# A change to a kernel

A Trainium2 kernel in raw Bass. Each change is traced through the code before it is run; then its result is given, and at the end why.

## The inputs

The reference program's inputs, by name, type and shape:

~~~text
x: float32 [2, 1024, 2048]
ctx_4096: float32 [2, 2048, 2048]
g_xattn: float32 [1]
g_ffn: float32 [1]
L0_xattn_x1_scale: float32 [1]
L0_xattn_x1_zp: float32 [1]
L0_xattn_x2_scale: float32 [1]
L0_xattn_x2_zp: float32 [1]
L0_ffn_A: float32 [4, 16, 2048]
L0_ffn_B: float32 [4, 2048, 16]
L0_ffn_Wr: float32 [4, 2048]
~~~

## The kernel

This version passes the check below. Parts that the changes do not touch are left out, as marked.

~~~python
from contextlib import ExitStack
import concourse.bass as bass
import concourse.mybir as mybir
ALU = mybir.AluOpType
ACT = mybir.ActivationFunctionType
AX = mybir.AxisListType
F32 = mybir.dt.float32
F32R = mybir.dt.float32r
BF16 = mybir.dt.bfloat16
F16 = mybir.dt.float16
I32 = mybir.dt.int32
U8 = mybir.dt.uint8
P = 128
BANK = 512
HALF = 1024
ROUND = 1.5 * 2.0 ** 23
QMAX = 255.0
EPS = 1e-5
BYTE_BASE = 1024.0
LORA_SCALE = 4.0
E, R = 4, 16
ER = E * R
J = ER + E
RING = 5
FIRST = 4
STEADY = 9
UNITS = 17
EXPONENT = 0x7F800000
TWICE_BIAS = float(0x7F000000)
def build(nc, x, ctx_in, params, lora_a, lora_b, out):
    B, M, D = x.shape
    K, N = ctx_in.shape[1:]
    KT, NB = K // P, N // BANK
    TILES = B * M // P
    PER_B = M // P
    LAST = TILES - 1
    HK = HALF // P
    assert (D, N, KT, NB, 2 * ER) == (2 * HALF, D, 16, 4, P)
    x_rows = x.rearrange("b m d -> (b m) d")
    out_rows = out.rearrange("b m d -> (b m) d")
    ctx_pairs = ctx_in.rearrange("b (j p two) n -> (b j) two p n", p=P, two=2)
    with ExitStack() as stack:
        def sb(name, shape, dt):
            return stack.enter_context(nc.sbuf_tensor(name, shape, dt))
        def sem(name):
            return stack.enter_context(nc.semaphore(name))
        q2 = sb("q2", [P, B, KT, N], F16)
        xr = sb("xr", [P, RING, D], F32)
        q1T = sb("q1T", [P, FIRST, KT, P], F16)
        lora_bT = sb("lora_bT", [P, N], F32R)
        a_parts = sb("a_parts", [P, KT, 2, J], F16)
        work0 = sb("work0", [P, HALF], F32)
        c_code = sb("c_code", [P, 2, HALF], F16)
        x_byte = sb("x_byte", [P, D], U8)
        h_parts = sb("h_parts", [P, 2, D], F16)
        hT = sb("hT", [P, 2, HK, P], F16)
        ident_h = sb("ident_h", [P, P], F16)
        ident_f = sb("ident_f", [P, P], F32)
        scales = sb("scales", [P, 2, J], F32)
        mids = sb("mids", [P, J], F32)
        gated = sb("gated", [P, 2, ER], F32)
        gT_hi = sb("gT_hi", [P, P], F32R)
        gT_lo = sb("gT_lo", [P, P], F32R)
        rest_part = sb("rest_part", [P, 3, 2], BF16)
        rest_any = sb("rest_any", [P, 1], I32)
        SMALL = 340
        small_tile = sb("small_tile", [P, SMALL], F32)
        used = [0]
        def small(*dims):
            n, first = 1, used[0]
            for d in dims:
                n *= d
            used[0] += n
            assert used[0] <= SMALL
            view = small_tile[:, first:first + n]
            if len(dims) == 2:
                return view.rearrange("p (a b) -> p a b", b=dims[1])
            if len(dims) == 3:
                return view.rearrange("p (a b c) -> p a b c", b=dims[1], c=dims[2])
            return view
        par = small(6)
        inv_s = small(2)
        centre = small(2)
        neg_centre = small(2)
        low_centre = small(1)
        rest = small(2)
        rest_tmp = small(2)
        rest_flag = small(2)
        gates_raw = small(2)
        gain = small(2)
        half_neg = small(1)
        x_stats = small(NB, 6)
        x_mv = small(2)
        x_var = small(1)
        x_rstd = small(1)
        q_scale = small(2)
        q_neg = small(1)
        h_stats = small(2, NB, 6)
        h_mv = small(2, 2)
        h_var = small(1)
        h_rstd = small(2)
        h_bias = small(2)
        before = small(E, E)
        beats = small(E, 2, E)
        rank = small(E)
        neg_top = small(1)
        expd = small(E)
        kept = small(E, R)
        kept_sum = small(1)
        kept_inv = small(1)
        a_amax = small(J)
        a_max = small(1)
        a_pow = small(1)
        a_inv = small(1)
        def bank(name):
            return stack.enter_context(nc.psum_tensor(name, [P, BANK], F32))
        h_hi, h_lo = h_parts[:, 0, :], h_parts[:, 1, :]
        ps_main = [bank("ps_main0"), bank("ps_main1")]
        ps_turn = [bank("ps_turn0"), bank("ps_turn1")]
        ps_mid = bank("ps_mid")
        ps_gate = bank("ps_gate")
        ps_delta = [bank("ps_delta0"), bank("ps_delta1")]
        first_banks = [ps_turn, [ps_mid, ps_gate], ps_delta, ps_main]
        def product_bank(b, n):
            return first_banks[b][n % 2] if b < FIRST else ps_main[n % 2]
        def parts_done(b, n):
            if b >= FIRST:
                return NB * b + n + 1
            return 2 * b + n + 1 + (2 * FIRST - 2 if n >= 2 else 0)
        def place(i):
            return (0, i % KT, i // KT) if i < 2 * KT else (1, (i - 2 * KT) // 2, i % 2)
        late_unit = (8, 9, 10, 11, 12, 13, 14, 15, 16, 13, 14, 15, 14, 15, 15, 16)
        unit_of = [i % KT for i in range(3 * KT)] + list(late_unit)
        def unit_turn(i):
            had = [j for j in range(i) if unit_of[j] == unit_of[i]]
            return (had[-1] if had else None), len(had)
        par_loaded, a_loaded, b_loaded = sem("par_loaded"), sem("a_loaded"), sem("b_loaded")
        x_loaded = [[sem(f"x_loaded{r}{h}") for h in range(2)] for r in range(RING)]
        row_loaded = [sem(f"row_loaded{s}") for s in range(UNITS)]
        out_stored = [sem(f"out_stored{r}") for r in range(RING)]
        ident_zero, ident_ready, masks_ready = sem("ident_zero"), sem("ident_ready"), sem("masks_ready")
        par_step, consts_ready, tanh_done = sem("par_step"), sem("consts_ready"), sem("tanh_done")
        a_turned, a_step, a_scale_ready = sem("a_turned"), sem("a_step"), sem("a_scale_ready")
        a_part_step, a_ready, b_step, b_ready = sem("a_part_step"), sem("a_ready"), sem("b_step"), sem("b_ready")
        row_scaled, row_coded = sem("row_scaled"), sem("row_coded")
        x_stats_done, x_mv_ready, x_var_ready, x_rstd_ready = sem("x_stats_done"), sem("x_mv_ready"), sem("x_var_ready"), sem("x_rstd_ready")
        q_step, q_scale_ready, x_scaled = sem("q_step"), sem("q_scale_ready"), sem("x_scaled")
        q1_turned, q1T_first, q1T_ready = sem("q1_turned"), sem("q1T_first"), sem("q1T_ready")
        main_done, x1_ready = sem("main_done"), sem("x1_ready")
        h_stats_done, h_mv_ready, h_var_ready, h_rstd_ready = sem("h_stats_done"), sem("h_mv_ready"), sem("h_var_ready"), sem("h_rstd_ready")
        h_bias_ready, h2_ready, h_hi_ready, h_lo_ready = sem("h_bias_ready"), sem("h2_ready"), sem("h_hi_ready"), sem("h_lo_ready")
        hi_turned, hiT_ready = sem("hi_turned"), sem("hiT_ready")
        lo_turned, loT_ready = sem("lo_turned"), [sem("loT_ready0"), sem("loT_ready1")]
        hi_used, lo_used, mids_read, mids_scaled = sem("hi_used"), sem("lo_used"), sem("mids_read"), sem("mids_scaled")
        gate_step, top_ready, exp_done = sem("gate_step"), sem("top_ready"), sem("exp_done")
        gated_ready, gate_turned, gT_step, gT_ready = sem("gated_ready"), sem("gate_turned"), sem("gT_step"), sem("gT_ready")
        dve_waited, base_ready = sem("dve_waited"), sem("base_ready")
        delta_done, out_ready = sem("delta_done"), sem("out_ready")
        block = stack.enter_context(nc.Block())
        def wait(eng, s, value):
            if value > 0:
                eng.wait_ge(s, value)
        def batch(b):
            return b // PER_B
        def cols(n):
            return slice(n * BANK, (n + 1) * BANK)
        def half(h):
            return slice(h * HALF, (h + 1) * HALF)
        def as16(ps, dt):
            return ps[:, :].bitcast(dt)
        def turn_bank(b):
            return first_banks[b][0] if b < FIRST else ps_gate
        def q1T_of(b):
            return q1T[:, b if b < FIRST else 2 * (b % 2), :, :]
        def wait_q1T(eng, b):
            eng.wait_ge(q1T_first if b < 2 else q1T_ready, b + 1 if b < 2 else b - 1)
        staged = q2[:, 1, :, :].bitcast(F32)
        spare_unit = q1T[:, 3, :, :].rearrange("p k m -> p (k m)").bitcast(F32)
        work = [work0[:, :], q1T[:, 1, :, :].rearrange("p k m -> p (k m)").bitcast(F32)]
        c_byte = c_code[:, :, :].rearrange("p s n -> p (s n)").bitcast(U8).rearrange("p (s n two) -> p s n two", s=2, two=2)[:, :, :, 0]
        x_pair = x_byte[:, :].bitcast(F16)
        a_raw = xr[:, RING - 1, 0:KT * J]
        b_raw = h_parts[:, :, :].rearrange("p c n -> p (c n)").bitcast(F32)
        def stage(i):
            return spare_unit if unit_of[i] == UNITS - 1 else staged[:, unit_of[i], :]
        @block.sync
        def _(sp):
            def load_x(b, h):
                if b == RING - 1:
                    sp.wait_ge(a_ready, 1)
                wait(sp, out_stored[b % RING], 32 * (b // RING))
                sp.dma_start(xr[:, b % RING, half(h)], x_rows[bass.ts(b, P), half(h)]).then_inc(x_loaded[b % RING][h], 16)
            def load_row(i):
                batch_of, k, h = place(i)
                before_it, _ = unit_turn(i)
                if before_it is not None:
                    sp.wait_ge(row_scaled, before_it + 1)
                elif unit_of[i] == UNITS - 1:
                    sp.wait_ge(main_done, parts_done(3, 3))
                sp.dma_start(stage(i), ctx_pairs[(KT * batch_of + k) // 2, k % 2, :, half(h)]).then_inc(row_loaded[unit_of[i]], 16)
            def load_a():
                sp.dma_start(a_raw, lora_a).then_inc(a_loaded, 16)
            def load_b():
                sp.dma_start(b_raw, lora_b).then_inc(b_loaded, 16)
            def store(b, h):
                sp.wait_ge(out_ready, NB * b + 2 * h + 2)
                sp.dma_start(out_rows[bass.ts(b, P), half(h)], xr[:, b % RING, half(h)]).then_inc(out_stored[b % RING], 16)
            sp.dma_start(par[:, :], params.unsqueeze(0).to_broadcast([P, 6])).then_inc(par_loaded, 16)
            load_x(0, 0)
            load_x(0, 1)
# ... lines 211 to 286 left out
                sp.dma_start(out_rows[bass.ts(LAST, P), cols(n)], xr[:, LAST % RING, cols(n)]).then_inc(out_stored[LAST % RING], 16)
            for r in range(RING):
                sp.wait_ge(out_stored[r], 32 * len(range(r, TILES, RING)) + (32 if r == LAST % RING else 0))
        @block.gpsimd
        def _(pool):
            nc.gpsimd.memset(c_code[:, :, :], BYTE_BASE).then_inc(base_ready, 1)
            nc.gpsimd.memset(half_neg[:, :], -0.5).then_inc(masks_ready, 1)
            nc.gpsimd.memset(ident_h[:, :], 0.0).then_inc(ident_zero, 1)
            nc.gpsimd.memset(ident_f[:, :], 0.0).then_inc(ident_zero, 1)
            nc.gpsimd.memset(before[:, :, :], 1.0).then_inc(ident_zero, 1)
            pool.wait_ge(ident_zero, 3)
            for m in (ident_h, ident_f):
                nc.gpsimd.affine_select(out=m[:, :], in_=m[:, :], compare_op=ALU.not_equal, fill=1.0, base=0,
                                        pattern=[[-1, P]], channel_multiplier=1).then_inc(ident_ready, 1)
            nc.gpsimd.affine_select(out=before[:, :, :], in_=before[:, :, :], compare_op=ALU.is_gt, fill=0.0, base=0,
                                    pattern=[[1, E], [-1, E]], channel_multiplier=0).then_inc(masks_ready, 1)
            pool.wait_ge(masks_ready, 2)
            def power_x(b):
                pool.wait_ge(x_var_ready, b + 1)
                nc.gpsimd.tensor_tensor(x_rstd[:, :], x_var[:, :], half_neg[:, :], ALU.pow).then_inc(x_rstd_ready, 1)
            def power_h(b):
                pool.wait_ge(h_var_ready, b + 1)
                wait(pool, h2_ready, 2 * (b - 1))
                nc.gpsimd.tensor_tensor(h_rstd[:, b % 2:b % 2 + 1], h_var[:, :], half_neg[:, :], ALU.pow).then_inc(h_rstd_ready, 1)
            def low_part(b, h):
                pool.wait_ge(h2_ready, 2 * b + h + 1)
                pool.wait_ge(h_hi_ready, b + 1)
                wait(pool, lo_turned, 2 * (b - 1) + h + 1)
                nc.gpsimd.tensor_tensor(h_lo[:, half(h)], work[h], h_hi[:, half(h)], ALU.subtract).then_inc(h_lo_ready, 1)
            def split_a():
                a_view = a_raw.rearrange("p (k j) -> p k j", j=J)
                pool.wait_ge(a_loaded, 16)
                pool.wait_ge(a_scale_ready, 1)
                nc.gpsimd.tensor_tensor(a_view, a_view, scales[:, 1, :].unsqueeze(1).to_broadcast([P, KT, J]), ALU.mult).then_inc(a_part_step, 1)
                pool.wait_ge(a_part_step, 1)
                nc.gpsimd.tensor_copy(a_parts[:, :, 0, :], a_view).then_inc(a_part_step, 1)
                pool.wait_ge(a_part_step, 2)
                nc.gpsimd.tensor_tensor(a_parts[:, :, 1, :], a_view, a_parts[:, :, 0, :], ALU.subtract).then_inc(a_ready, 1)
            for b in range(0, 4):
                power_x(b)
            split_a()
            power_x(4)
            power_h(0)
            for b in range(1, 4):
                power_h(b)
                low_part(b - 1, 0)
                low_part(b - 1, 1)
            low_part(3, 0)
            low_part(3, 1)
            power_x(5)
            for b in range(6, 8):
                power_h(b - 2)
                low_part(b - 2, 0)
                power_x(b)
                low_part(b - 2, 1)
            power_h(6)
            power_x(8)
# ... lines 344 to 355 left out
            power_h(LAST)
        @block.scalar
        def _(act):
            act.wait_ge(par_loaded, 16)
            nc.scalar.activation(gates_raw[:, :], par[:, 4:6], ACT.Tanh).then_inc(tanh_done, 1)
            act.wait_ge(consts_ready, 1)
            act.wait_ge(base_ready, 1)
            def scale_row(i):
                act.wait_ge(row_loaded[unit_of[i]], 16 * (unit_turn(i)[1] + 1))
                wait(act, row_coded, i - 1)
                nc.scalar.activation(c_byte[:, i % 2, :], stage(i), ACT.Identity,
                                     bias=par[:, 3:4], scale=inv_s[:, 1:2]).then_inc(row_scaled, 1)
            def scale_x(b):
                act.wait_ge(q_scale_ready, b + 1)
                wait(act, q1_turned, b)
                nc.scalar.activation(x_byte[:, :], xr[:, b % RING, :], ACT.Identity,
                                     bias=q_scale[:, 1:2], scale=q_scale[:, 0:1]).then_inc(x_scaled, 1)
            def copy_q1T(b):
                act.wait_ge(q1_turned, b + 1)
                if b >= FIRST:
                    last_user = {FIRST: 0, FIRST + 1: 2}.get(b, b - 2)
                    act.wait_ge(main_done, parts_done(last_user, NB - 1))
                nc.scalar.activation(q1T_of(b).rearrange("p (j two) m -> p j two m", two=2),
                                     as16(turn_bank(b), U8).rearrange("p (j m two) -> p j two m", m=P, two=2),
                                     ACT.Identity, bias=neg_centre[:, 0:1], scale=1.0).then_inc(q1T_ready, 1)
            def high_part(b):
                act.wait_ge(h_bias_ready, b + 1)
                wait(act, hi_turned, 2 * b)
                wait(act, h_lo_ready, 2 * b)
                if b == 0:
                    act.wait_ge(b_ready, 1)
                nc.scalar.activation(h_hi[:, :], xr[:, b % RING, :], ACT.Identity,
                                     bias=h_bias[:, b % 2:b % 2 + 1], scale=h_rstd[:, b % 2:b % 2 + 1]).then_inc(h_hi_ready, 1)
            def normal_half(b, h):
                if b == 0 and h == 1:
                    act.wait_ge(main_done, parts_done(1, NB - 1))
                nc.scalar.activation(work[h], xr[:, b % RING, half(h)], ACT.Identity,
                                     bias=h_bias[:, b % 2:b % 2 + 1], scale=h_rstd[:, b % 2:b % 2 + 1]).then_inc(h2_ready, 1)
            def copy_hiT(b, h):
                act.wait_ge(hi_turned, 2 * b + h + 1)
                wait(act, lo_used, 2 * (b - 1) + h + 1)
                nc.scalar.copy(hT[:, h, :, :], as16(ps_turn[h], F16).rearrange("p (k m) -> p k m", m=P)).then_inc(hiT_ready, 1)
            def copy_loT(b):
                act.wait_ge(lo_turned, 2 * b + 1)
                act.wait_ge(hi_used, 2 * b + 1)
                nc.scalar.copy(hT[:, 0, :, :], as16(ps_turn[0], F16).rearrange("p (k m) -> p k m", m=P)).then_inc(loT_ready[0], 1)
            def gate_exp(b):
                act.wait_ge(top_ready, b + 1)
                nc.scalar.activation(expd[:, :], mids[:, ER:J], ACT.Exp, bias=neg_top[:, :], scale=1.0).then_inc(exp_done, 1)
            scale_row(0)
            scale_row(1)
            scale_x(0)
            scale_row(2)
            scale_row(3)
            scale_row(4)
            scale_x(1)
            scale_row(5)
# ... lines 413 to 536 left out
        def _(pe):
# ... lines 538 to 540 left out
            def turn_q1(b, gates):
                pe.wait_ge(x_scaled, b + 1)
                if b == FIRST:
                    pe.wait_ge(x1_ready, parts_done(1, 3))
                if b > FIRST:
                    wait_q1T(pe, b - 1)
                wait(pe, gT_ready, gates)
                for j in range(HK):
                    mm = pe.transpose(as16(turn_bank(b), F16)[:, j * P:(j + 1) * P], x_pair[:, j * P:(j + 1) * P], ident_h[:, :])
                mm.then_inc(q1_turned, 1)
            def rests(b, n, acc):
                r1 = [rest_part[:, c, 0:1].to_broadcast([P, P]) for c in range(3)]
                r2 = [rest_part[:, c, 1:2].to_broadcast([P, BANK]) for c in range(3)]
                with pe.Fori(0, KT) as k:
                    for c in range(3):
                        pe.matmul(acc[:, :], r1[c], q2[:, batch(b), k, cols(n)], start=False, stop=False)
                        pe.matmul(acc[:, :], q1T_of(b)[:, k, :], r2[c], start=False, stop=False)
                        for c2 in range(3):
                            pe.matmul(acc[:, :], r1[c], r2[c2], start=False, stop=False)
            def product(b, n, k, general):
                if general and k == KT - 1:
                    rests(b, n, product_bank(b, n))
                mm = pe.matmul(product_bank(b, n)[:, :], q1T_of(b)[:, k, :], q2[:, batch(b), k, cols(n)],
                               start=(k == 0), stop=(k == KT - 1))
                if k == KT - 1:
                    mm.then_inc(main_done, 1)
            def rows(b, h, first, end, general):
                if first == 0:
                    wait_q1T(pe, b)
                    if h == 1:
                        pe.wait_ge(x1_ready, parts_done(b, 1))
                    elif b == FIRST - 1:
                        pe.wait_ge(a_scale_ready, 1)
                for k in range(first, end):
                    pe.wait_ge(row_coded, h * KT + k + 1)
                    for n in (2 * h, 2 * h + 1):
                        product(b, n, k, general)
            def main(b, n, general, first=0, end=KT):
                if first == 0:
                    pe.wait_ge(x1_ready, parts_done(b, n - 2) if n >= 2 else parts_done(b - 1, n + 2))
                    if n == 0:
                        wait_q1T(pe, b)
                for k in range(first, end):
                    if b == PER_B and n % 2 == 0:
                        pe.wait_ge(row_coded, 2 * KT + 2 * k + n // 2 + 1)
                    product(b, n, k, general)
            def turn_hi(b, h):
                pe.wait_ge(h_hi_ready, b + 1)
                if b == 0:
                    pe.wait_ge(x1_ready, parts_done(0, 2 + h))
                wait(pe, loT_ready[h], b)
                for k in range(HK):
                    mm = pe.transpose(as16(ps_turn[h], F16)[:, k * P:(k + 1) * P], h_hi[:, (h * HK + k) * P:(h * HK + k + 1) * P], ident_h[:, :])
                mm.then_inc(hi_turned, 1)
            def turn_lo(b, h):
                pe.wait_ge(h_lo_ready, 2 * b + h + 1)
                pe.wait_ge(hiT_ready, 2 * b + h + 1)
                for k in range(HK):
                    mm = pe.transpose(as16(ps_turn[h], F16)[:, k * P:(k + 1) * P], h_lo[:, (h * HK + k) * P:(h * HK + k + 1) * P], ident_h[:, :])
                mm.then_inc(lo_turned, 1)
            def mid_hi(b, h):
                pe.wait_ge(hiT_ready, 2 * b + h + 1)
                if h == 0:
                    wait(pe, mids_read, b)
                    if b == 0:
                        pe.wait_ge(x1_ready, parts_done(1, 2))
                        pe.wait_ge(a_ready, 1)
                for k in range(HK):
                    kk = h * HK + k
                    mm = pe.matmul(ps_mid[:, 0:2 * J], hT[:, h, k, :], a_parts[:, kk, :, :].rearrange("p c j -> p (c j)"),
                                   start=(kk == 0), stop=False)
                mm.then_inc(hi_used, 1)
            def mid_lo(b, h):
                pe.wait_ge(loT_ready[h], b + 1)
                for k in range(HK):
                    kk = h * HK + k
                    mm = pe.matmul(ps_mid[:, J:2 * J], hT[:, h, k, :], a_parts[:, kk, 0, :], start=False, stop=(kk == KT - 1))
                mm.then_inc(lo_used, 1)
            def turn_gate(b, q1):
                pe.wait_ge(gated_ready, b + 1)
                if b == 0:
                    pe.wait_ge(x1_ready, parts_done(1, 3))
                if q1 > FIRST:
                    wait_q1T(pe, q1 - 1)
                wait(pe, gT_ready, b)
                pe.transpose(ps_gate[:, 0:P], gated[:, :, :].rearrange("p d j -> p (d j)"), ident_f[:, :]).then_inc(gate_turned, 1)
            def delta(b, n):
                pe.wait_ge(gT_step, b + 1)
                if b == 0 and n < 2:
                    pe.wait_ge(x1_ready, parts_done(2, 2 + n))
                    pe.wait_ge(b_ready, 1)
                wait(pe, out_ready, NB * b + n - 1)
                pe.matmul(ps_delta[n % 2][:, :], gT_hi[:, :], lora_bT[:, cols(n)], start=True, stop=False)
                pe.wait_ge(gT_ready, b + 1)
                pe.matmul(ps_delta[n % 2][:, :], gT_lo[:, :], lora_bT[:, cols(n)], start=False, stop=True).then_inc(delta_done, 1)
# ... lines 636 to 648 left out
            def scales_of_a():
                pe.wait_ge(a_step, 1)
                pe.transpose(ps_main[1][0:J, 0:P], a_amax[:, :], ident_f[:, :]).then_inc(a_turned, 1)
            def spread_scales():
                pe.wait_ge(a_step, 4)
                pe.matmul(ps_main[1][:, P:P + J], a_pow[0:J, :].to_broadcast([J, P]), ident_f[0:J, 0:J], start=True, stop=True)
                pe.matmul(ps_main[1][:, P + J:P + 2 * J], a_inv[0:J, :].to_broadcast([J, P]), ident_f[0:J, 0:J], start=True,
                          stop=True).then_inc(a_turned, 1)
            def program(general):
# ... lines 658 to 957 left out
        GATE_STEPS = 7
        @block.vector
        def _(dve):
            def parameters():
                dve.wait_ge(par_loaded, 16)
                nc.vector.reciprocal(inv_s[:, :], par[:, 0:2]).then_inc(par_step, 1)
                nc.vector.tensor_scalar(centre[:, :], par[:, 2:4], 0.0, QMAX, ALU.max, ALU.min).then_inc(par_step, 1)
                dve.wait_ge(par_step, 2)
                nc.vector.tensor_scalar(centre[:, :], centre[:, :], ROUND, -ROUND, ALU.add, ALU.add).then_inc(par_step, 1)
                dve.wait_ge(par_step, 3)
                nc.vector.tensor_scalar(neg_centre[:, :], centre[:, :], -1.0, None, ALU.mult).then_inc(par_step, 1)
                nc.vector.tensor_scalar(low_centre[:, :], centre[:, 1:2], -1.0, -BYTE_BASE, ALU.mult, ALU.add).then_inc(par_step, 1)
                dve.wait_ge(par_step, 5)
                dve.sem_inc(consts_ready, 1)
            def rests_of_points():
                nc.vector.tensor_tensor(rest[:, :], centre[:, :], par[:, 2:4], ALU.subtract).then_inc(par_step, 1)
                dve.wait_ge(par_step, 6)
                nc.vector.tensor_copy(rest_part[:, 0, :], rest[:, :]).then_inc(par_step, 1)
                nc.vector.tensor_scalar(rest_flag[:, :], rest[:, :], 0.0, None, ALU.not_equal).then_inc(par_step, 1)
                dve.wait_ge(par_step, 8)
                nc.vector.tensor_tensor(rest_tmp[:, :], rest[:, :], rest_part[:, 0, :], ALU.subtract).then_inc(par_step, 1)
                nc.vector.tensor_reduce(rest_any[:, :], rest_flag[:, :], AX.X, ALU.max).then_inc(par_step, 1)
                dve.wait_ge(par_step, 10)
                nc.vector.tensor_copy(rest_part[:, 1, :], rest_tmp[:, :]).then_inc(par_step, 1)
                dve.wait_ge(par_step, 11)
                nc.vector.tensor_tensor(rest_part[:, 2, :], rest_tmp[:, :], rest_part[:, 1, :], ALU.subtract).then_inc(par_step, 1)
                dve.wait_ge(tanh_done, 1)
                nc.vector.tensor_scalar(gain[:, 0:1], gates_raw[:, 0:1], par[:, 0:1], par[:, 1:2], ALU.mult, ALU.mult).then_inc(par_step, 1)
                nc.vector.tensor_scalar(gain[:, 1:2], gates_raw[:, 1:2], LORA_SCALE, None, ALU.mult).then_inc(par_step, 1)
                dve.wait_ge(par_step, 14)
                dve.sem_inc(consts_ready, 1)
            def code_row(i):
                batch_of, k, h = place(i)
                dve.wait_ge(row_scaled, i + 1)
                nc.vector.tensor_scalar(q2[:, batch_of, k, half(h)], c_code[:, i % 2, :], low_centre[:, :], None, ALU.add).then_inc(row_coded, 1)
            def stats_x(b, h):
                dve.wait_ge(x_loaded[b % RING][h], 16 * (b // RING + 1))
                for n in (2 * h, 2 * h + 1):
                    nc.vector.bn_stats(x_stats[:, n, :], xr[:, b % RING, cols(n)]).then_inc(x_stats_done, 1)
            def var_x(b):
                dve.wait_ge(x_stats_done, NB * (b + 1))
                dve.sem_inc(dve_waited, 1)
                nc.vector.bn_aggr(x_mv[:, :], x_stats[:, :, :].rearrange("p n s -> p (n s)")).then_inc(x_mv_ready, 1)
                dve.wait_ge(x_mv_ready, b + 1)
                nc.vector.tensor_scalar(x_var[:, :], x_mv[:, 1:2], EPS, None, ALU.add).then_inc(x_var_ready, 1)
            def scale_of_x(b):
                dve.wait_ge(x_rstd_ready, b + 1)
                wait(dve, x_scaled, b)
                nc.vector.tensor_scalar(q_scale[:, 0:1], x_rstd[:, :], inv_s[:, 0:1], None, ALU.mult).then_inc(q_step, 1)
                nc.vector.tensor_scalar(q_neg[:, :], x_rstd[:, :], inv_s[:, 0:1], -1.0, ALU.mult, ALU.mult).then_inc(q_step, 1)
                dve.wait_ge(q_step, 2 * b + 2)
                nc.vector.tensor_scalar(q_scale[:, 1:2], x_mv[:, 0:1], q_neg[:, :], par[:, 2:3], ALU.mult, ALU.add).then_inc(q_scale_ready, 1)
            def copy_q1T(b):
                dve.wait_ge(q1_turned, b + 1)
                nc.vector.tensor_scalar(q1T_of(b).rearrange("p (j two) m -> p j two m", two=2),
                                        as16(turn_bank(b), U8).rearrange("p (j m two) -> p j two m", m=P, two=2),
                                        neg_centre[:, 0:1], None, ALU.add).then_inc(q1T_first, 1)
            def largest_of_a():
                dve.wait_ge(a_loaded, 16)
                nc.vector.tensor_reduce(a_amax[:, :], a_raw.rearrange("p (k j) -> p j k", j=J), AX.X, ALU.max,
                                        apply_absolute_value=True).then_inc(a_step, 1)
            def powers_of_a():
                dve.wait_ge(a_turned, 1)
                nc.vector.tensor_reduce(a_max[0:J, :], ps_main[1][0:J, 0:P], AX.X, ALU.max).then_inc(a_step, 1)
                dve.wait_ge(a_step, 2)
                nc.vector.tensor_scalar(a_pow[0:J, :].bitcast(I32), a_max[0:J, :].bitcast(I32), EXPONENT, None, ALU.bitwise_and).then_inc(a_step, 1)
                dve.wait_ge(a_step, 3)
                nc.vector.tensor_scalar(a_inv[0:J, :].bitcast(I32), a_pow[0:J, :].bitcast(I32), -1.0, TWICE_BIAS,
                                        ALU.mult, ALU.add).then_inc(a_step, 1)
            def copy_scales():
                dve.wait_ge(a_turned, 2)
                nc.vector.tensor_copy(scales[:, :, :].rearrange("p s j -> p (s j)"), ps_main[1][:, P:P + 2 * J]).then_inc(a_scale_ready, 1)
            def high_of_b():
                dve.wait_ge(b_loaded, 16)
                nc.vector.tensor_scalar(lora_bT[:, :], b_raw, gain[:, 1:2], None, ALU.mult).then_inc(b_step, 1)
            def low_of_b():
                dve.wait_ge(b_step, 1)
                nc.vector.scalar_tensor_tensor(out=lora_bT[ER:P, :], in0=b_raw[ER:P, :], scalar=gain[ER:P, 1:2],
                                               in1=lora_bT[ER:P, :].bitcast(F32), op0=ALU.mult, op1=ALU.subtract).then_inc(b_ready, 1)
            def add_main(b, n):
                dve.wait_ge(main_done, parts_done(b, n))
                x1 = xr[:, b % RING, cols(n)]
                nc.vector.scalar_tensor_tensor(out=x1, in0=product_bank(b, n)[:, :], scalar=gain[:, 0:1], in1=x1,
                                               op0=ALU.mult, op1=ALU.add).then_inc(x1_ready, 1)
            def stats_h(b, n):
                dve.wait_ge(x1_ready, parts_done(b, n))
                nc.vector.bn_stats(h_stats[:, b % 2, n, :], xr[:, b % RING, cols(n)]).then_inc(h_stats_done, 1)
            def var_h(b):
                dve.wait_ge(h_stats_done, NB * (b + 1))
                dve.sem_inc(dve_waited, 1)
                nc.vector.bn_aggr(h_mv[:, b % 2, :], h_stats[:, b % 2, :, :].rearrange("p n s -> p (n s)")).then_inc(h_mv_ready, 1)
                dve.wait_ge(h_mv_ready, b + 1)
                wait(dve, h_rstd_ready, b)
                nc.vector.tensor_scalar(h_var[:, :], h_mv[:, b % 2, 1:2], EPS, None, ALU.add).then_inc(h_var_ready, 1)
            def bias_h(b):
                dve.wait_ge(h_rstd_ready, b + 1)
                nc.vector.tensor_scalar(h_bias[:, b % 2:b % 2 + 1], h_mv[:, b % 2, 0:1], h_rstd[:, b % 2:b % 2 + 1], -1.0,
                                        ALU.mult, ALU.mult).then_inc(h_bias_ready, 1)
            def copy_loT(b):
                dve.wait_ge(lo_turned, 2 * b + 2)
                dve.wait_ge(hi_used, 2 * b + 2)
                nc.vector.tensor_copy(hT[:, 1, :, :], as16(ps_turn[1], F16).rearrange("p (k m) -> p k m", m=P)).then_inc(loT_ready[1], 1)
            def step(b, n):
                dve.wait_ge(gate_step, GATE_STEPS * b + n)
            def rank_gates(b):
                dve.wait_ge(lo_used, 2 * b + 2)
                nc.vector.tensor_reduce(mids[:, :], ps_mid[:, 0:2 * J].rearrange("p (c j) -> p j c", j=J), AX.X, ALU.add).then_inc(mids_read, 1)
                dve.wait_ge(mids_read, b + 1)
                nc.vector.tensor_tensor(mids[:, :], mids[:, :], scales[:, 0, :], ALU.mult).then_inc(mids_scaled, 1)
                dve.wait_ge(mids_scaled, b + 1)
                logits = mids[:, ER:J]
                each = logits.unsqueeze(1).to_broadcast([P, E, E])
                own = logits.unsqueeze(2).to_broadcast([P, E, E])
                nc.vector.tensor_reduce(neg_top[:, :], logits, AX.X, ALU.max, negate=True).then_inc(top_ready, 1)
                nc.vector.tensor_tensor(beats[:, :, 0, :], each, own, ALU.is_gt).then_inc(gate_step, 1)
                nc.vector.tensor_tensor(beats[:, :, 1, :], each, own, ALU.is_equal).then_inc(gate_step, 1)
                step(b, 2)
                nc.vector.tensor_tensor(beats[:, :, 1, :], beats[:, :, 1, :], before[:, :, :], ALU.mult).then_inc(gate_step, 1)
                step(b, 3)
                nc.vector.tensor_reduce(rank[:, :], beats[:, :, :, :].rearrange("p e c j -> p e (c j)"), AX.X, ALU.add).then_inc(gate_step, 1)
            def weigh(b):
                step(b, 4)
                dve.wait_ge(exp_done, b + 1)
                nc.vector.scalar_tensor_tensor(out=kept[:, :, :], in0=rank[:, :].unsqueeze(2).to_broadcast([P, E, R]), scalar=1.5,
                                               in1=expd[:, :].unsqueeze(2).to_broadcast([P, E, R]),
                                               op0=ALU.is_lt, op1=ALU.mult).then_inc(gate_step, 1)
                step(b, 5)
                nc.vector.tensor_reduce(kept_sum[:, :], kept[:, :, 0], AX.X, ALU.add).then_inc(gate_step, 1)
                step(b, 6)
                nc.vector.reciprocal(kept_inv[:, :], kept_sum[:, :]).then_inc(gate_step, 1)
                step(b, 7)
                nc.vector.scalar_tensor_tensor(out=gated[:, :, :], in0=mids[:, 0:ER].unsqueeze(1).to_broadcast([P, 2, ER]),
                                               scalar=kept_inv[:, :],
                                               in1=kept[:, :, :].rearrange("p e r -> p (e r)").unsqueeze(1).to_broadcast([P, 2, ER]),
                                               op0=ALU.mult, op1=ALU.mult).then_inc(gated_ready, 1)
            def split_gate(b):
                dve.wait_ge(gate_turned, b + 1)
                wait(dve, delta_done, NB * b)
                nc.vector.tensor_copy(gT_hi[:, :], ps_gate[:, 0:P]).then_inc(gT_step, 1)
                dve.wait_ge(gT_step, b + 1)
                nc.vector.tensor_tensor(gT_lo[:, :], ps_gate[:, 0:P], gT_hi[:, :].bitcast(F32), ALU.subtract).then_inc(gT_ready, 1)
            def add_delta(b, n):
                dve.wait_ge(delta_done, NB * b + n + 1)
                x1 = xr[:, b % RING, cols(n)]
                src = ps_main[n - 2] if b == LAST and n >= 2 else ps_delta[n % 2]
                nc.vector.tensor_tensor(x1, src[:, :], x1, ALU.add).then_inc(out_ready, 1)
            parameters()
            stats_x(0, 0)
            stats_x(0, 1)
            var_x(0)
            rests_of_points()
            scale_of_x(0)
# ... lines 1110 to 1366 left out
                add_delta(b - 2, 0)
                bias_h(b - 1)
                add_delta(b - 2, 1)
                if b < LAST:
                    stats_x(b + 1, 0)
                add_main(b, 0)
                stats_h(b, 0)
                add_delta(b - 2, 2)
                add_delta(b - 2, 3)
                if b < LAST:
                    stats_x(b + 1, 1)
                    var_x(b + 1)
                add_main(b, 1)
                stats_h(b, 1)
                if b < LAST:
                    scale_of_x(b + 1)
                copy_loT(b - 1)
                add_main(b, 2)
                rank_gates(b - 1)
                stats_h(b, 2)
                weigh(b - 1)
            split_gate(LAST - 1)
            add_main(LAST, 3)
            stats_h(LAST, 3)
            var_h(LAST)
            add_delta(LAST - 1, 0)
            bias_h(LAST)
            dve.wait_ge(h_bias_ready, TILES)
            dve.wait_ge(h_lo_ready, 2 * LAST)
            for h in range(2):
                nc.vector.tensor_scalar(work[h], xr[:, LAST % RING, half(h)], h_rstd[:, LAST % 2:LAST % 2 + 1],
                                        h_bias[:, LAST % 2:LAST % 2 + 1], ALU.mult, ALU.add).then_inc(h2_ready, 1)
            dve.wait_ge(h2_ready, 2 * TILES)
            dve.wait_ge(lo_turned, 2 * LAST)
            dve.wait_ge(h_hi_ready, TILES)
            for h in range(2):
                nc.vector.tensor_tensor(h_lo[:, half(h)], work[h], h_hi[:, half(h)], ALU.subtract).then_inc(h_lo_ready, 1)
            for n in range(1, NB):
                add_delta(LAST - 1, n)
            copy_loT(LAST)
            rank_gates(LAST)
            weigh(LAST)
            split_gate(LAST)
            for n in range(NB):
                add_delta(LAST, n)
def kernel(**inputs):
    import numpy as np
    import concourse.bacc as bacc
    from concourse.bass_utils import run_bass_kernel_spmd
    params = np.concatenate([np.asarray(inputs[n]).reshape(1) for n in (
        "L0_xattn_x1_scale", "L0_xattn_x2_scale", "L0_xattn_x1_zp", "L0_xattn_x2_zp", "g_xattn", "g_ffn")])
    a = np.asarray(inputs["L0_ffn_A"])
    b = np.asarray(inputs["L0_ffn_B"])
    a_rows = np.concatenate([a.reshape(ER, -1), np.asarray(inputs["L0_ffn_Wr"])], axis=0)
    a_cols = a_rows.T.reshape(-1, P, J).transpose(1, 0, 2).reshape(P, -1)
    b_cols = b.transpose(0, 2, 1).reshape(ER, -1)
    arrays, args = {}, []
    nc = bacc.Bacc("TRN2", target_bir_lowering=False, num_devices=1, dynamic_dma_scratch_size=128)
    for name, value in (("x", inputs["x"]), ("ctx_4096", inputs["ctx_4096"]), ("params", params), ("A", a_cols),
                        ("B", np.concatenate([b_cols, b_cols], axis=0))):
        value = np.ascontiguousarray(value)
        arrays[f"in_{name}"] = value
        args.append(nc.dram_tensor(f"in_{name}", value.shape, mybir.dt.from_np(value.dtype), kind="ExternalInput").ap())
    out = nc.dram_tensor("out_x", inputs["x"].shape, F32, kind="ExternalOutput").ap()
    build(nc, *args, out)
# ... lines 1432 to 1434 left out
~~~

## The check

Each version is built for the chip and then run in the instruction-level simulator with its race detector on. The run must end, and the outputs must be finite and agree with the reference within bounds. A version can fail by a data race, a semaphore race, a deadlock, NaN or inf, wrong values, a read of memory that it has not written, or a refusal by the build. The simulator fills memory that was never written with NaN and refuses most reads of bytes that still belong to an earlier tile.

## Change 1, to the kernel above

~~~diff
--- before.py
+++ after.py
@@ -101,11 +101,8 @@
         h_rstd = small(2)
         h_bias = small(2)
         before = small(E, E)
-        beats = small(E, 2, E)
-        rank = small(E)
         neg_top = small(1)
         expd = small(E)
-        kept = small(E, R)
         kept_sum = small(1)
         kept_inv = small(1)
         a_amax = small(J)
@@ -120,6 +117,12 @@
         ps_mid = bank("ps_mid")
         ps_gate = bank("ps_gate")
         ps_delta = [bank("ps_delta0"), bank("ps_delta1")]
+        after = [3 * J, 3 * J + E, 3 * J + E + 2 * E * E, 3 * J + 2 * E + 2 * E * E, 3 * J + 2 * E + 2 * E * E + ER]
+        mids_sum = ps_mid[:, 2 * J:3 * J]
+        logits_too = ps_mid[:, after[0]:after[1]]
+        beats = ps_mid[:, after[1]:after[2]].rearrange("p (a b c) -> p a b c", b=2, c=E)
+        rank = ps_mid[:, after[2]:after[3]]
+        kept = ps_mid[:, after[3]:after[4]].rearrange("p (e r) -> p e r", r=R)
         first_banks = [ps_turn, [ps_mid, ps_gate], ps_delta, ps_main]
         def product_bank(b, n):
             return first_banks[b][n % 2] if b < FIRST else ps_main[n % 2]
@@ -312,7 +315,10 @@
                 pool.wait_ge(h2_ready, 2 * b + h + 1)
                 pool.wait_ge(h_hi_ready, b + 1)
                 wait(pool, lo_turned, 2 * (b - 1) + h + 1)
-                nc.gpsimd.tensor_tensor(h_lo[:, half(h)], work[h], h_hi[:, half(h)], ALU.subtract).then_inc(h_lo_ready, 1)
+                for c in range(2):
+                    part = slice(c * BANK, (c + 1) * BANK)
+                    nc.gpsimd.tensor_tensor(h_lo[:, half(h)][:, part], work[h][:, part], h_hi[:, half(h)][:, part],
+                                            ALU.subtract).then_inc(h_lo_ready, 1)
             def split_a():
                 a_view = a_raw.rearrange("p (k j) -> p k j", j=J)
                 pool.wait_ge(a_loaded, 16)
@@ -381,7 +387,7 @@
             def high_part(b):
                 act.wait_ge(h_bias_ready, b + 1)
                 wait(act, hi_turned, 2 * b)
-                wait(act, h_lo_ready, 2 * b)
+                wait(act, h_lo_ready, 4 * b)
                 if b == 0:
                     act.wait_ge(b_ready, 1)
                 nc.scalar.activation(h_hi[:, :], xr[:, b % RING, :], ACT.Identity,
@@ -593,7 +599,7 @@
                     mm = pe.transpose(as16(ps_turn[h], F16)[:, k * P:(k + 1) * P], h_hi[:, (h * HK + k) * P:(h * HK + k + 1) * P], ident_h[:, :])
                 mm.then_inc(hi_turned, 1)
             def turn_lo(b, h):
-                pe.wait_ge(h_lo_ready, 2 * b + h + 1)
+                pe.wait_ge(h_lo_ready, 4 * b + 2 * h + 2)
                 pe.wait_ge(hiT_ready, 2 * b + h + 1)
                 for k in range(HK):
                     mm = pe.transpose(as16(ps_turn[h], F16)[:, k * P:(k + 1) * P], h_lo[:, (h * HK + k) * P:(h * HK + k + 1) * P], ident_h[:, :])
@@ -601,7 +607,7 @@
             def mid_hi(b, h):
                 pe.wait_ge(hiT_ready, 2 * b + h + 1)
                 if h == 0:
-                    wait(pe, mids_read, b)
+                    wait(pe, gated_ready, b)
                     if b == 0:
                         pe.wait_ge(x1_ready, parts_done(1, 2))
                         pe.wait_ge(a_ready, 1)
@@ -1061,12 +1067,13 @@
                 dve.wait_ge(gate_step, GATE_STEPS * b + n)
             def rank_gates(b):
                 dve.wait_ge(lo_used, 2 * b + 2)
-                nc.vector.tensor_reduce(mids[:, :], ps_mid[:, 0:2 * J].rearrange("p (c j) -> p j c", j=J), AX.X, ALU.add).then_inc(mids_read, 1)
+                nc.vector.tensor_reduce(mids_sum, ps_mid[:, 0:2 * J].rearrange("p (c j) -> p j c", j=J), AX.X, ALU.add).then_inc(mids_read, 1)
                 dve.wait_ge(mids_read, b + 1)
-                nc.vector.tensor_tensor(mids[:, :], mids[:, :], scales[:, 0, :], ALU.mult).then_inc(mids_scaled, 1)
-                dve.wait_ge(mids_scaled, b + 1)
+                nc.vector.tensor_tensor(mids[:, :], mids_sum, scales[:, 0, :], ALU.mult).then_inc(mids_scaled, 1)
+                nc.vector.tensor_tensor(logits_too, mids_sum[:, ER:J], scales[:, 0, ER:J], ALU.mult).then_inc(mids_scaled, 1)
+                dve.wait_ge(mids_scaled, 2 * b + 2)
                 logits = mids[:, ER:J]
-                each = logits.unsqueeze(1).to_broadcast([P, E, E])
+                each = logits_too.unsqueeze(1).to_broadcast([P, E, E])
                 own = logits.unsqueeze(2).to_broadcast([P, E, E])
                 nc.vector.tensor_reduce(neg_top[:, :], logits, AX.X, ALU.max, negate=True).then_inc(top_ready, 1)
                 nc.vector.tensor_tensor(beats[:, :, 0, :], each, own, ALU.is_gt).then_inc(gate_step, 1)
@@ -1074,11 +1081,11 @@
                 step(b, 2)
                 nc.vector.tensor_tensor(beats[:, :, 1, :], beats[:, :, 1, :], before[:, :, :], ALU.mult).then_inc(gate_step, 1)
                 step(b, 3)
-                nc.vector.tensor_reduce(rank[:, :], beats[:, :, :, :].rearrange("p e c j -> p e (c j)"), AX.X, ALU.add).then_inc(gate_step, 1)
+                nc.vector.tensor_reduce(rank, beats[:, :, :, :].rearrange("p e c j -> p e (c j)"), AX.X, ALU.add).then_inc(gate_step, 1)
             def weigh(b):
                 step(b, 4)
                 dve.wait_ge(exp_done, b + 1)
-                nc.vector.scalar_tensor_tensor(out=kept[:, :, :], in0=rank[:, :].unsqueeze(2).to_broadcast([P, E, R]), scalar=1.5,
+                nc.vector.scalar_tensor_tensor(out=kept[:, :, :], in0=rank.unsqueeze(2).to_broadcast([P, E, R]), scalar=1.5,
                                                in1=expd[:, :].unsqueeze(2).to_broadcast([P, E, R]),
                                                op0=ALU.is_lt, op1=ALU.mult).then_inc(gate_step, 1)
                 step(b, 5)
@@ -1392,7 +1399,7 @@
             add_delta(LAST - 1, 0)
             bias_h(LAST)
             dve.wait_ge(h_bias_ready, TILES)
-            dve.wait_ge(h_lo_ready, 2 * LAST)
+            dve.wait_ge(h_lo_ready, 4 * LAST)
             for h in range(2):
                 nc.vector.tensor_scalar(work[h], xr[:, LAST % RING, half(h)], h_rstd[:, LAST % 2:LAST % 2 + 1],
                                         h_bias[:, LAST % 2:LAST % 2 + 1], ALU.mult, ALU.add).then_inc(h2_ready, 1)
@@ -1400,7 +1407,7 @@
             dve.wait_ge(lo_turned, 2 * LAST)
             dve.wait_ge(h_hi_ready, TILES)
             for h in range(2):
-                nc.vector.tensor_tensor(h_lo[:, half(h)], work[h], h_hi[:, half(h)], ALU.subtract).then_inc(h_lo_ready, 1)
+                nc.vector.tensor_tensor(h_lo[:, half(h)], work[h], h_hi[:, half(h)], ALU.subtract).then_inc(h_lo_ready, 2)
             for n in range(1, NB):
                 add_delta(LAST - 1, n)
             copy_loT(LAST)
~~~

### Trace

1. The diff, in order.
- Small buffers: `beats`, `rank`, `kept` leave `small_tile`, which only shrinks the use of SBUF.
- Bank `ps_mid`: five views appear after the matmul columns: `mids_sum`, `logits_too`, `beats`, `rank`, `kept`.
- `low_part`: one Pool subtraction becomes two of 512 columns, each adding 1 to `h_lo_ready`.
- `high_part`: the wait goes from 2b to 4b.
- `turn_lo`: the wait becomes 4b+2h+2.
- `mid_hi`: `mids_read` is replaced by `gated_ready`.
- `rank_gates`: sums go to PSUM, one more multiply is added, and `mids_scaled` now rises by 2 a tile.
- `weigh`: `rank` is now a view of `ps_mid`, used without `[:, :]`.
- Vector tail: `h_lo_ready` is awaited at 4·LAST, and two subtractions add 2 each.

2. Extents in the bank. J = 64+4 = 68 and E = 4, so `after` = [204, 208, 240, 244, 308].
- The matmuls own columns 0:136.
- `mids_sum` is 136:204 and `logits_too` is 204:208.
- `beats` is 208:240 (32 = 4·2·4), `rank` is 240:244 and `kept` is 244:308 (4·16).
- There is no overlap, and the end, 308, lies under 512. All elements are 4-byte, so the PSUM write rule of the Trainium skill's PSUM page is met. The `rearrange` with b=2, c=4 leaves a=4, as `small(E, 2, E)` gave.

3. Does any Vector instruction now take two tensor inputs from PSUM? The PSUM page says the second would read as zeros. The operands, one instruction at a time:
- `mids` and `logits_too`: `mids_sum` PSUM, `scales` SBUF.
- Both comparisons: `each` is `logits_too` in PSUM, `own` is `mids` in SBUF.
- Tie mask: `beats` PSUM, `before` SBUF.
- `kept`: `rank` PSUM, `expd` SBUF.
- `gated`: `mids` SBUF, `kept` PSUM, with `kept_inv` a pointer scalar in SBUF.
- The reductions have one input each.
So the count is never above one. `own`, which reads `mids` in SBUF, is what keeps the comparisons legal. `logits_too` is the same product of the same two operands as `mids[:, ER:J]`, so `is_equal` on the diagonal still compares equal numbers.

4. Read-after-write on the Vector queue, where a DRAIN is no fence.
- `mids_sum` is written with `mids_read`, and `dve.wait_ge(mids_read, b + 1)` precedes both multiplies.
- These add 2 to `mids_scaled`; the wait is 2b+2: 2 at b=0, 8 at b=3. Both products are complete before `neg_top` and the comparisons.
- `beats` is awaited at steps 2 and 3, `rank` at 4, `kept` at 5.
- `gate_step` still rises by two comparisons, mask, rank, kept, sum, reciprocal = 7 = `GATE_STEPS`.
Every new PSUM column is therefore written under its own name before its first read, so stale product data from tile 1 (which uses `ps_mid` as a product bank) is never consumed.

5. Does a matmul disturb the scratch, or run beside it? `mid_hi` with `start=(kk == 0)` clears written bits of the whole bank, but not data, and its output is only 0:136. Vector writes do not change the bits, and `mid_lo` accumulates on 68:136, whose bits `mid_hi` set. The concurrency question is sharper, because TensorE and VectorE must not touch one bank at once even at disjoint columns. For tile b, Vector enters only after `dve.wait_ge(lo_used, 2 * b + 2)`, the last matmul of both halves. It leaves with `gated`, which reads `kept` and increments `gated_ready`. `mid_hi(b, 0)` now awaits `gated_ready` at b: 1 for tile 1, LAST for the last. The old `mids_read` would have let matmuls in while `beats` was worked on; the new wait covers the whole tenancy. Of these gate values ScalarE reads only `mids` and `neg_top`, both in SBUF. For tile 0, `parts_done(1, 2)` on `x1_ready` keeps the product drain out of the bank, as far as the printed users show.

6. Can the later wait form a cycle? `mid_hi(b, 0)` needs `weigh(b-1)`, which needs `rank_gates(b-1)` (matmuls already earlier on PE) and `gate_exp(b-1)`. In the printed steady Vector loop, `weigh(b-1)` ends step b, while `bias_h(b)` comes in step b+1. `mid_hi(b, 0)` already needs `hiT_ready` for b, which needs `h_hi` and so `bias_h(b)`. The new wait thus asks for something Vector already had to finish issuing earlier, including its own wait on `exp_done`. At the end, `weigh(LAST - 1)` precedes `bias_h(LAST)` likewise. The first tiles' Vector order lies in lines left out, as does PE's `program`; that part cannot be traced.

7. `h_lo_ready` counts. Pool gives 4 per tile.
- Tile 0: `turn_lo` awaits 2 and 4.
- Tile 3: 14 and 16.
- Before LAST: 4·LAST in all.
`high_part(b)` at 4b guards both `h_hi` and `work` against overwriting while Pool still reads. The last tile's increments come from Vector: 2 per half, giving 4·LAST+2 and 4·LAST+4, exactly what `turn_lo(LAST, h)` awaits. Could Pool and Vector both satisfy one wait? Vector awaits 4·LAST before `work` is rewritten, and then the subtractions, so Pool is finished. `high_part(LAST)` cannot be met by Vector's increments, since Vector first awaits `h_hi_ready` at TILES. The printed `low_part` calls keep their `lo_turned` guard ahead of both pieces.

8. Pool pieces: h=1, c=1 covers columns 512:1024 of `work[1]` and 1536:2048 of `h_hi` and `h_lo`. The two pieces are disjoint and do not read each other, so no wait between them is owed. All operands are SBUF.

9. `then_inc(h_lo_ready, 2)` on a compute instruction: the Trainium skill's overview says compute semaphores increment by 1. Whether the builder refuses a 2 is not shown, and the arithmetic with 2 is right. This remains the one residual doubt about the build.

10. Weighing: no printed line yields a race, an illegal PSUM pair or a miscount. The riskiest access is the Vector scratch in the matmuls' bank, closed by `wait(pe, gated_ready, b)` with `lo_used` on the other side. Behind it rank the increment of 2 (a refusal) and the unseen early order (a hang). The forecast is a pass.

Verdict before the run: it passes the check (chance of passing: 77 in 100).

### Result

The version passed the check.

## Why change 1 passed

A near version was refused by the build:

~~~text
AssertionError: tensor_tensor: in0 and in1 cannot both be in PSUM; an instruction reads at most one non-scalar input from PSUM (copy one to SBUF first)
  line 1434, in kernel: build(nc, *args, out)
  line 962, in build: @block.vector
  line 1211, in _: rank_gates(0)
  line 1075, in rank_gates: nc.vector.tensor_tensor(beats[:, :, 0, :], each, own, ALU.is_gt).then_inc(gate_step, 1)
~~~

From that version to this one (the hunks that bear on the fault; one other is left out):

~~~diff
--- before.py
+++ after.py
@@ -58,4 +58,5 @@
         ident_f = sb("ident_f", [P, P], F32)
         scales = sb("scales", [P, 2, J], F32)
+        mids = sb("mids", [P, J], F32)
         gated = sb("gated", [P, 2, ER], F32)
         gT_hi = sb("gT_hi", [P, P], F32R)
@@ -118,7 +118,10 @@
         ps_gate = bank("ps_gate")
         ps_delta = [bank("ps_delta0"), bank("ps_delta1")]
-        mids = ps_mid[:, 2 * J:3 * J]
-        beats = ps_mid[:, 3 * J:3 * J + 2 * E * E].rearrange("p (a b c) -> p a b c", b=2, c=E)
-        rank = ps_mid[:, 3 * J + 2 * E * E:3 * J + 2 * E * E + E]
+        after = [3 * J, 3 * J + E, 3 * J + E + 2 * E * E, 3 * J + 2 * E + 2 * E * E, 3 * J + 2 * E + 2 * E * E + ER]
+        mids_sum = ps_mid[:, 2 * J:3 * J]
+        logits_too = ps_mid[:, after[0]:after[1]]
+        beats = ps_mid[:, after[1]:after[2]].rearrange("p (a b c) -> p a b c", b=2, c=E)
+        rank = ps_mid[:, after[2]:after[3]]
+        kept = ps_mid[:, after[3]:after[4]].rearrange("p (e r) -> p e r", r=R)
         first_banks = [ps_turn, [ps_mid, ps_gate], ps_delta, ps_main]
         def product_bank(b, n):
@@ -605,5 +608,5 @@
                 pe.wait_ge(hiT_ready, 2 * b + h + 1)
                 if h == 0:
-                    wait(pe, mids_read, b)
+                    wait(pe, gated_ready, b)
                     if b == 0:
                         pe.wait_ge(x1_ready, parts_done(1, 2))
@@ -1065,10 +1068,11 @@
             def rank_gates(b):
                 dve.wait_ge(lo_used, 2 * b + 2)
-                nc.vector.tensor_reduce(mids, ps_mid[:, 0:2 * J].rearrange("p (c j) -> p j c", j=J), AX.X, ALU.add).then_inc(mids_read, 1)
+                nc.vector.tensor_reduce(mids_sum, ps_mid[:, 0:2 * J].rearrange("p (c j) -> p j c", j=J), AX.X, ALU.add).then_inc(mids_read, 1)
                 dve.wait_ge(mids_read, b + 1)
-                nc.vector.tensor_tensor(mids, mids, scales[:, 0, :], ALU.mult).then_inc(mids_scaled, 1)
-                dve.wait_ge(mids_scaled, b + 1)
+                nc.vector.tensor_tensor(mids[:, :], mids_sum, scales[:, 0, :], ALU.mult).then_inc(mids_scaled, 1)
+                nc.vector.tensor_tensor(logits_too, mids_sum[:, ER:J], scales[:, 0, ER:J], ALU.mult).then_inc(mids_scaled, 1)
+                dve.wait_ge(mids_scaled, 2 * b + 2)
                 logits = mids[:, ER:J]
-                each = logits.unsqueeze(1).to_broadcast([P, E, E])
+                each = logits_too.unsqueeze(1).to_broadcast([P, E, E])
                 own = logits.unsqueeze(2).to_broadcast([P, E, E])
                 nc.vector.tensor_reduce(neg_top[:, :], logits, AX.X, ALU.max, negate=True).then_inc(top_ready, 1)
~~~

The place where the change could most easily have broken is the first comparison in `rank_gates`. Both `each` and `own` are tensor inputs, and a Vector instruction may take at most one tensor input from PSUM. The near version's message states that rule, and the Trainium skill's PSUM page gives the same limit for VectorE.

In the near version `mids = ps_mid[:, 2 * J:3 * J]`, and `logits = mids[:, ER:J]` fed both broadcasts. Both inputs of `nc.vector.tensor_tensor(beats[:, :, 0, :], each, own, ALU.is_gt)` lay in PSUM, and the build refused that line.

Here `mids = sb("mids", [P, J], F32)` holds the scaled logits in SBUF. A second multiply writes the same product to `logits_too` in PSUM, so `each` is PSUM and `own` is SBUF. `dve.wait_ge(mids_scaled, 2 * b + 2)` covers both products, and equal factors keep `is_equal` sound. `gated` pairs `mids` (SBUF) with `kept` (PSUM), also one PSUM tensor.

The scratch now shares a bank with the matmuls. `wait(pe, gated_ready, b)` holds the next tile's matmuls until `gated` has read `kept`. The near version's `wait(pe, mids_read, b)` would likely have let them in earlier; its build stopped first, so that is not run.

The trace in hindsight. Step 3 decided it: it counted PSUM inputs one instruction at a time and named `mids` in SBUF as what keeps the comparisons legal, which is the message's point. Its listing and the columns [204, 208, 240, 244, 308] recount correctly, as do the `h_lo_ready` values 2, 4, 14, 16 and the 7 gate steps.

Step 1 is false in "which only shrinks the use of SBUF": `small_tile` stays `[P, SMALL]` with `SMALL = 340`; only the columns handed out drop, by 32 + 4 + 64 = 100.

The doubt of step 9 is settled for the build: `then_inc(h_lo_ready, 2)` was accepted. The doubt of step 6, which rested on left-out early order, is settled for the simulator: no hang. The chip was not run.

To carry over. When Vector scratch moves from SBUF to PSUM, count the PSUM tensor inputs of each instruction that reads it, including two views of one buffer, and check that the next matmuls into that bank wait for the last scratch read.
